# A change to a kernel

A Trainium2 kernel in raw Bass. Each change is traced through the code before it is run; then its result is given, and at the end why.

## The inputs

The reference program's inputs, by name, type and shape:

~~~text
x: float32 [4, 512, 512]
ctx_1024: float32 [4, 512, 256]
L0_xattn_in_proj_w: float32 [512, 256]
L0_xattn_conv_w: float32 [512, 4]
L0_xattn_conv_b: float32 [512]
L0_xattn_x_proj_w: float32 [48, 512]
L0_xattn_dt_proj_w: float32 [512, 16]
L0_xattn_dt_proj_b: float32 [512]
L0_xattn_A_log: float32 [512, 16]
L0_xattn_D: float32 [512]
L0_ffn_w1: float32 [2048, 512]
L0_ffn_w2: float32 [512, 2048]
L1_xattn_Wq: float32 [512, 2048]
L1_xattn_Wk: float32 [256, 2048]
L1_xattn_Wv: float32 [256, 2048]
L1_xattn_Wo: float32 [2048, 512]
L1_xattn_gq: float32 [128]
L1_xattn_gk: float32 [128]
L1_ffn_gate: float32 [8, 512]
L1_ffn_expert_bias: float32 [8]
L1_ffn_w1: float32 [8, 256, 512]
L1_ffn_w2: float32 [8, 512, 256]
L1_ffn_w3: float32 [8, 256, 512]
L1_ffn_shared_w1: float32 [256, 512]
L1_ffn_shared_w2: float32 [512, 256]
L1_ffn_shared_w3: float32 [256, 512]
~~~

## The kernel

This version passes the check below. Parts that the changes do not touch are left out, as marked.

~~~python
import concourse.bass as bass
from concourse import mybir
from contextlib import ExitStack
F32 = mybir.dt.float32
BF16 = mybir.dt.bfloat16
ALU = mybir.AluOpType
ACT = mybir.ActivationFunctionType
AX = mybir.AxisListType
RMAX = bass.bass_isa.ReduceOp.max
P = 128
B, L, DM = 4, 512, 512
NT = L // P
NC = DM // P
CD = 256
CC = CD // P
DI, DS, DC, DR = 512, 16, 4, 16
EC = DI // P
HID = 2048
HG, HK = HID // 512, HID // P
H, D = 16, 128
GH = 2
NG = H // GH
GW = GH * D
# ... lines 24 to 31 left out
TC = 8
# ... lines 33 to 39 stand in the diff
FIRST = [("A", 0), ("A", 1), ("CV", 0), ("CV", 1), ("B", 0), ("C", 0), ("TERN", 0)]
LAST = [s for s in ORDER if s[0] not in ("A", "CV", "B", "C")]
def offsets(order):
    at, out = {"px": 0, "py": 0}, {}
# ... lines 44 to 46 left out
    assert all(n % 2 == 0 for n in at.values())
    return out, {r: n // 2 for r, n in at.items()}
HALF_START = {"px": 3, "py": 0}
# ... lines 50 to 59 stand in the diff
    ctx = ExitStack()
    with ctx:
        def sb(name, shape, dt=F32):
            return ctx.enter_context(nc.sbuf_tensor(name, shape, dt))
        def sem(name):
            return ctx.enter_context(nc.semaphore(name))
# ... lines 66 to 72 stand in the diff
        ones = sb("ones", [P, P])
        tri = sb("tri", [P, E_, E_])
        minus_half = sb("minus_half", [P, 8])
        minus_magic = sb("minus_magic", [P, 1])
        eps = sb("eps", [P, 1])
# ... lines 78 to 86 left out
        kgain = sb("kgain", [P, 1])
# ... lines 88 to 95 left out
        xc = sb("xc", [P, NT, DM])
        xnT = sb("xnT", [P, NC, L])
        ctx_att = sb("ctx_att", [P, CC, L])
# ... lines 99 to 115 left out
        oT = sb("oT", [P, GH, L])
        ftmp = oT[:]
        v_sb = sb("v_sb", [P, NT, GW])
        xqT = v_sb[:].rearrange("p t w -> p (t w)").bitcast(BF16).rearrange("p (c q) -> p c q", c=NC)
        qk_raw = sb("qk_raw", [P, 2, NT, GW])
        qraw = qk_raw[:, 0]
# ... lines 122 to 125 left out
        hqm = qkT[:].rearrange("p j h q -> p (j h q)")
# ... lines 127 to 133 stand in the diff
        w_abs = qk_raw[:].rearrange("p j t w -> p (j t w)")
# ... lines 135 to 140 left out
        wk = sb("wk", [P, CC, GW])
        wq = sb("wq", [P, NC, GW])
        wv = sb("wv", [P, CC, GW])
        wo = sb("wo", [P, GH, DM])
        rden = sb("rden", [P, GH, NT])
        den = sb("den", [P, GH, NT])
# ... lines 147 to 157 stand in the diff
        ln_r = sb("ln_r", [P, 4, NT])
# ... lines 159 to 179 left out
        px = [ctx.enter_context(nc.psum_tensor(f"px{i}", [P, 512], F32)) for i in range(2)]
        pp = [ctx.enter_context(nc.psum_tensor(f"pp{i}", [P, 512], F32)) for i in range(2)]
        ps = [ctx.enter_context(nc.psum_tensor(f"ps{i}", [P, 512], F32)) for i in range(2)]
# ... lines 183 to 197 left out
        gain_step = sem("gain_step")
# ... lines 199 to 203 left out
        ctx_att_in = sem("ctx_att_in")
        px_full = [sem("px_full0"), sem("px_full1")]
        px_drained = [sem("px_drained0"), sem("px_drained1")]
# ... lines 207 to 219 left out
        hc_done = [sem("hc_done0"), sem("hc_done1")]
# ... lines 221 to 231 left out
        wk_in, wq_in, wv_in, wo_in = sem("wk_in"), sem("wq_in"), sem("wv_in"), sem("wo_in")
        pp_full = [sem("pp_full0"), sem("pp_full1")]
        pp_drained = [sem("pp_drained0"), sem("pp_drained1")]
# ... lines 235 to 245 stand in the diff
        q_scaled = sem("q_scaled")
        ds_step = [sem("ds_step0"), sem("ds_step1")]
        rden_done = sem("rden_done")
        po_full = sem("po_full")
# ... lines 250 to 269 left out
        def at(turn_, seg, j):
            halves, off = turn_
            banks, full, drained = rings[RING[seg[0]]]
            use = off[seg] + j
            return banks[use % 2][:], full[use % 2], drained[use % 2], halves[RING[seg[0]]] + use // 2 + 1
        def wait_drained(eng, turn_, seg, js):
            for j in js:
                _, _, drained, n = at(turn_, seg, j)
                eng.wait_ge(drained, n)
        def units_before(b):
# ... lines 280 to 299 stand in the diff
        def bc_of(s, g, i):
            if s is FIRST_SCAN:
# ... lines 302 to 304 left out
        def tern_at(j, i, q):
            use = OFF_FIRST[("TERN", 0)] + 5 * i + q
            return use % 2, HALF_START["px"] + 5 * j + use // 2 + 1
# ... lines 308 to 314 stand in the diff
        def for_batches(eng, turn):
            with eng.Fori(0, B - 1) as b:
# ... lines 317 to 331 left out
        def _(sp):
# ... lines 333 to 356 left out
            def bc_load(dst, in_, n):
                src = bc_dram.rearrange("(w n) l -> n w l", w=2)[n].rearrange("(o w) l -> o w l", o=1)
                sp.dma_start(dst, src.broadcast_to((P, 2, L))).then_inc(in_, 16)
            def w_load(which, g):
                name, dst, s, chunk = {"k": ("Wk", wk, wk_in, CC), "q": ("Wq", wq, wq_in, NC), "v": ("Wv", wv, wv_in, CC)}[which]
                src = dram[name].rearrange("(c p) w -> p c w", p=P)
# ... lines 363 to 391 stand in the diff
            def w_stage(r, i, which):
                if which == 1:
                    src = dram["w1"].rearrange("(r t p) d -> r p t d", t=4, p=P)[r]
                else:
                    src = dram["w2"].rearrange("(r t p) d -> r p t d", t=1, p=P)[r - HG]
                sp.dma_start(stage[i].rearrange("p (t d) -> p t d", t=4 if which == 1 else 1), src).then_inc(stage_in[i], 16)
# ... lines 398 to 403 left out
            bc_store(0, before_turns)
# ... lines 405 to 415 stand in the diff
                        bc_load(bc_first[r % 2][:, i], (bc_odd_in if r % 2 else bc_in)[i], (r + 2) * GH + i)
                    sp.wait_ge(stage_used[r % 2], r // 2 + 1)
# ... lines 418 to 442 stand in the diff
                def group(g, nxt):
                    G = b * NG + g
                    bank, n = pp_at(G, units_after(b), "Q", 1)
                    sp.wait_ge(pp_full[bank], n)
                    if nxt is not None:
# ... lines 448 to 462 stand in the diff
                        bc_load(bc[:, i], bc_in[i], g * GH + GH + i)
                if not scan:
                    sp.wait_ge(x2_done, NT * B)
                    sp.wait_ge(x3_stored, 16 * B)
# ... lines 467 to 495 left out
        def _(pool):
# ... lines 497 to 516 left out
            def rstd(kind, call):
                pool.wait_ge(ln_step, 10 * call + 9)
                nc.gpsimd.tensor_tensor(ln_r[:, kind], ln_ve[:, kind], minus_half[:, 0:NT], ALU.pow).then_inc(ln_pow, 1)
# ... lines 520 to 532 stand in the diff
                rstd(1, 3 * b + 1)
# ... lines 534 to 540 stand in the diff
                        pool.wait_ge(full, n)
                    nc.gpsimd.dma_start(s_w1, dram["s_w1T"].rearrange("(c p) m -> p c m", p=P)).then_inc(mw_in, 16)
                def expert_load(e):
                    for dst, name in ((m_w1, "m_w1T"), (m_w3, "m_w3T"), (m_w2, "m_w2T")):
                        src = dram[name].rearrange("e (c p) m -> e p c m", p=P)
                        nc.gpsimd.dma_start(dst[:, e], src[e]).then_inc(mw_in, 16)
                def group(g):
                    G = b * NG + g
# ... lines 549 to 560 left out
        def _(act):
# ... lines 562 to 566 left out
            def scan_silu(s, turn_, part_):
                for e in range(*CV_PARTS[part_]):
                    bank, full, drained, n = at(turn_, ("CV", part_), e - CV_PARTS[part_][0])
                    act.wait_ge(full, n)
                    nc.scalar.activation(u[:, e], bank, ACT.Silu, bias=conv_b[:, e:e + 1]).then_inc(drained, 1)
# ... lines 572 to 597 left out
            def decay(s, g, i):
                S = s * NG + g
                if is_first(g):
                    act.wait_ge(sp_step, 4 * s + 3)
                act.wait_ge(scan_done[i], 4 * S + 4)
                for e in range(EC):
                    nc.scalar.activation(dA[i][:, e], delta[:, e], ACT.Exp, scale=a_neg[:, e, bass.ds(g * GH + i, 1)]).then_inc(exp_done[i], 1)
# ... lines 605 to 620 left out
            def w_out(j, i, which):
# ... lines 622 to 628 left out
                for q in range(4):
                    bank, n = tern_at(j, i, q + 1)
                    act.wait_ge(px_full[bank], n)
                    if which == 1:
                        dst, src = w1t[:, q, bass.ds(r * 512, 512)], px[bank][:]
                    else:
# ... lines 635 to 680 stand in the diff
                scan_silu(0, before_turns, part_)
# ... lines 682 to 688 left out
            for i in range(GH):
                decay(0, 0, i)
# ... lines 691 to 705 stand in the diff
                turn_ = turn_of(b, off)
                def rounded(seg, j, dst):
                    bank, full, drained, n = at(turn_, seg, j)
                    act.wait_ge(full, n)
                    nc.scalar.activation(dst, bank.rearrange("p (c q) -> p c q", c=4), ACT.Identity, bias=minus_magic[:, 0:1]).then_inc(drained, 1)
                def gelu(k):
                    wait_drained(act, turn_, ("F1", k), range(2, 4))
                    nc.scalar.activation(hbuf[:, k % 2], hbuf[:, k % 2], ACT.Gelu_apprx_tanh).then_inc(gelu_done, 1)
# ... lines 714 to 730 stand in the diff
                    scan_silu(b + 1, turn_, 1)
                gelu(0)
                gelu(1)
# ... lines 734 to 740 stand in the diff
                    scan_c(b + 1, turn_)
# ... lines 742 to 765 stand in the diff
                        for i in range(2):
                            for h in range(GH):
                                k = 2 * j + i
                                nc.scalar.activation(qraw[:, k, h * D:(h + 1) * D], pp[bank][:, i * GW + h * D:i * GW + (h + 1) * D], ACT.Square,
                                                     accum_out=ss[:, h * NT + k:h * NT + k + 1]).then_inc(sq_done, 1)
# ... lines 771 to 797 left out
                    def denominators_out(h):
                        act.wait_ge(rden_done, G * GH + h + 1)
                        bank, n = d_at(turn_, g, h)
                        act.wait_ge(px_full[bank], n)
                        nc.scalar.activation(den[:, h], px[bank][:, 0:NT], ACT.Copy).then_inc(px_drained[bank], 1)
                    def decays(i):
                        if scan:
# ... lines 805 to 813 stand in the diff
                        squares(0)
# ... lines 815 to 820 stand in the diff
                    if is_first(g):
                        act.wait_ge(rms_k_done, b + 2)
# ... lines 823 to 861 left out
        def _(dve):
# ... lines 863 to 869 stand in the diff
            V.tensor_tensor(kgain[:], gains[:, 0:1], gains[:, 1:2], ALU.mult).then_inc(gain_step, 1)
            dve.wait_ge(gain_step, 1)
            V.scalar_tensor_tensor(gains[:, 2:3], kgain[:], -1.0, kgain[:], ALU.mult, ALU.max).then_inc(gain_step, 1)
            dve.wait_ge(gain_step, 2)
            V.tensor_scalar(kgain[:], kgain[:], SCALE, None, ALU.mult).then_inc(gain_step, 1)
# ... lines 875 to 916 left out
            def scans(s, g, i):
                S = s * NG + g
                for e in range(EC):
                    if e == 0:
                        dve.wait_ge(dbu_done[i], S + 1)
                    dve.wait_ge(exp_done[i], 4 * S + e + 1)
                    V.tensor_tensor_scan(hb[i][:, e], dA[i][:, e], hb[i][:, e], 0.0, ALU.mult, ALU.add).then_inc(scan_done[i], 1)
# ... lines 924 to 1001 left out
            def turn(b, off, scan):
# ... lines 1003 to 1075 left out
                normalized(2, xc, apn)
                if scan:
                    softplus_end(b + 1)
# ... lines 1079 to 1088 stand in the diff
                        e = (G * GH + h) * NT
                        dve.wait_ge(p_exp, e + 2)
                        V.tensor_tensor(dsum[:, h], pT[:, h, 0], pT[:, h, 1], ALU.add).then_inc(ds_step[h], 1)
                        for k in range(2, NT):
                            dve.wait_ge(p_exp, e + k + 1)
                            dve.wait_ge(ds_step[h], G * (NT - 1) + k - 1)
                            V.tensor_tensor(dsum[:, h], dsum[:, h], pT[:, h, k], ALU.add).then_inc(ds_step[h], 1)
                    def recip(h):
                        bank, n = d_at(turn_, g, h)
# ... lines 1098 to 1105 stand in the diff
                            times_b(b + 1, g, 0)
                            scans(b + 1, g, 0)
# ... lines 1108 to 1111 left out
                    else:
                        if scan:
                            times_b(b + 1, g, 0)
# ... lines 1115 to 1125 stand in the diff
                    key_sums(G, 1)
# ... lines 1127 to 1202 left out
        def _(pe):
            def mm(out, lhsT, rhs, first, last, **kw):
                return nc.tensor.matmul(out, lhsT, rhs, start=first, stop=last, **kw)
# ... lines 1206 to 1260 left out
            def w_turned(j, i, which):
# ... lines 1262 to 1269 left out
                for q in range(4):
                    bank, n = tern_at(j, i, q + 1)
                    pe.wait_ge(px_drained[bank], n - 1)
                    for k in range(4):
                        at = k * DM + q * P if which == 1 else (4 * q + k) * P
                        out = px[bank][:, k * P:(k + 1) * P]
                        mm(out, w_plus[i][:, at:at + P], ident_bf[:], True, False)
                        m = mm(out, w_minus[i][:, at:at + P], minus_bf[:], False, True)
                    m.then_inc(px_full[bank], 1)
# ... lines 1279 to 1310 stand in the diff
            def turn(b, off, scan):
                turn_ = turn_of(b, off)
# ... lines 1313 to 1350 left out
                def ffn1_with_turned(k, k_turned):
                    ffn2_turned(k_turned, range(0, 2))
# ... lines 1353 to 1369 stand in the diff
                    scan_conv(b + 1, turn_, 1)
                ffn1(1)
# ... lines 1372 to 1389 stand in the diff
                        bank, full = use(turn_, ("AP", 0), k)
                        for c in range(NC):
                            m = nc.tensor.transpose(bank[:, c * P:(c + 1) * P], xn[:, k, c * P:(c + 1) * P], ident[:])
                        m.then_inc(full, 1)
                    wait_drained(pe, turn_, ("AP", 0), range(2, 4))
                def pp_use(G, kind, j):
                    bank, n = pp_at(G, units_after(b), kind, j)
                    pe.wait_ge(pp_drained[bank], n)
                    return bank
                def out_proj(g, k0, h):
                    G = b * NG + g
# ... lines 1401 to 1409 stand in the diff
                        pe.wait_ge(wq_in, 16 * G + 16)
                        bank = pp_use(G, "Q", j)
                        for i in range(2):
                            k = 2 * j + i
# ... lines 1414 to 1419 stand in the diff
                        for k in range(NT):
                            m = nc.tensor.transpose(pp[bank][:, k * P:(k + 1) * P], qraw[:, k, h * D:(h + 1) * D], ident[:])
                        m.then_inc(pp_full[bank], 1)
# ... lines 1423 to 1428 stand in the diff
                        if use >= 2:
# ... lines 1430 to 1436 stand in the diff
                            m.then_inc(po_full, 1)
                    def denominators(h):
                        pe.wait_ge(ds_step[h], (G + 1) * (NT - 1))
                        bank, n = d_at(turn_, g, h)
                        pe.wait_ge(px_drained[bank], n - 1)
                        for k in range(NT):
                            m = mm(px[bank][:, k:k + 1], dsum[:, h, k * P:(k + 1) * P], ones[:, 0:1], True, True)
                        m.then_inc(px_full[bank], 1)
                    if is_first(g):
# ... lines 1446 to 1459 stand in the diff
                    scores(0, 2)
# ... lines 1461 to 1553 left out
                xt_turned(0, 0, k)
# ... lines 1555 to 1561 stand in the diff
# ... lines 1562 to 1589 left out
~~~

## The check

Each version is built for the chip and then run in the instruction-level simulator with its race detector on. The run must end, and the outputs must be finite and agree with the reference within bounds. A version can fail by a data race, a semaphore race, a deadlock, NaN or inf, wrong values, a read of memory that it has not written, or a refusal by the build. The simulator fills memory that was never written with NaN and refuses most reads of bytes that still belong to an earlier tile.

## Change 1, to the kernel above

~~~diff
--- before.py
+++ after.py
@@ -33,7 +33,7 @@
 assert TC == NG == 2 * HG
 RING = {"F1": "px", "F2": "px", "W": "px", "POST": "px", "TERN": "px",
         "A": "py", "CV": "py", "XQ": "py", "B": "py", "F2T": "py", "C": "py", "AP": "py"}
-SEG_SIZE = {"A": 2, "XQ": 4, "F1": 4, "B": 2, "F2T": 4, "F2": 1, "C": 4, "AP": 4, "W": NG * (NT * GH + GH), "POST": 4, "TERN": 5 * TC}
+SEG_SIZE = {"A": 2, "XQ": 4, "F1": 4, "B": 2, "F2T": 4, "F2": 1, "C": 4, "AP": 4, "W": NG * (3 * 2 + GH), "POST": 4, "TERN": 5 * TC}
 CV_PARTS = [(0, 3), (3, EC)]
 ORDER = [("A", 0), ("POST", 0), ("A", 1), ("CV", 0), ("XQ", 0), ("F1", 0), ("CV", 1), ("F1", 1), ("B", 0), ("F2T", 0), ("F1", 2),
          ("F2", 0), ("C", 0), ("F2T", 1), ("F1", 3), ("F2", 1), ("F2T", 2), ("F2", 2), ("F2T", 3), ("F2", 3), ("AP", 0), ("W", 0)]
@@ -50,10 +50,12 @@
 OFF_FIRST, HALF_FIRST = offsets(FIRST)
 OFF_LOOP, HALF_LOOP = offsets(ORDER)
 OFF_LAST, HALF_LAST = offsets(LAST)
-U_FIRST, U_TURN = 12, 4
 U_ALL = B * NG
-KV_OFF = {"K": 0, "V": 2, "KT": 4}
-KV_HALF = 3
+U_TURN = 2
+G_FIRST = NG - U_TURN
+U_FIRST = G_FIRST * (B - 1)
+K_OFF = {"KT": 0, "SS": 2}
+K_HALF = 2
 PP_OFF = {"Q": 0, "QT": 2}
 PP_HALF = 2
 def program(nc, t):
@@ -66,7 +68,6 @@
         bc_dram = nc.dram_tensor("bc_dram", (2 * DS, L), F32).ap()
         x3_dram = nc.dram_tensor("x3_dram", (B, L, DM), F32).ap()
         kt_dram = nc.dram_tensor("kt_dram", (U_ALL, P, GH, L), F32).ap()
-        v_dram = nc.dram_tensor("v_dram", (U_ALL, P, NT, GW), F32).ap()
         ident = sb("ident", [P, P])
         ident_bf = sb("ident_bf", [P, P], BF16)
         minus_bf = sb("minus_bf", [P, P], BF16)
@@ -127,7 +128,7 @@
         qkT_bf = hqm.bitcast(BF16)
         dsum = sb("dsum", [P, 2, L])
         ctx_ssm = dsum
-        kraw = dsum[:].rearrange("p s q -> p (s q)").rearrange("p (t w) -> p t w", t=NT)
+        k_sq = dsum
         stage = [hbuf[:, i] for i in range(2)]
         w_plus = [qkT_bf[:, 0:HID], oT[:].rearrange("p h q -> p (h q)").bitcast(BF16)]
         w_minus = [qkT_bf[:, HID:2 * HID], xqT.rearrange("p c q -> p (c q)")]
@@ -147,11 +148,11 @@
         ss = sb("ss", [P, GH * NT])
         ssv = sb("ssv", [P, GH * NT])
         rms = sb("rms", [P, GH * NT])
-        ss_k = sb("ss_k", [P, GH * NT])
         ssv_k = sb("ssv_k", [P, U_ALL * GH * NT])
         rms_k = sb("rms_k", [P, U_ALL * GH * NT])
-        stages_first = (wo[:, :, :], wq[:, :, :])
-        stages_turn = (xnT[:, 0:GH, :], xnT[:, GH:2 * GH, :].rearrange("p c q -> p (c q)").rearrange("p (t w) -> p t w", t=NT))
+        k_stage_first = [wo[:, :, :], wq[:].rearrange("p c w -> p (c w)").rearrange("p (h q) -> p h q", h=GH)]
+        k_stage_turn = [xnT[:, 0:GH, :], xnT[:, GH:2 * GH, :]]
+        k_stage_end = qraw.rearrange("p t w -> p (t w)").rearrange("p (h q) -> p h q", h=GH)
         ln_st = sb("ln_st", [P, 4, NT, 6])
         ln_mv = sb("ln_mv", [P, 4, NT, 2])
         ln_ve = sb("ln_ve", [P, 4, NT])
@@ -235,11 +236,13 @@
         ps_full = [sem("ps_full0"), sem("ps_full1")]
         p_exp = sem("p_exp")
         sq_done = sem("sq_done")
-        kt_in, v_in = sem("kt_in"), sem("v_in")
-        k_stored, v_stored = sem("k_stored"), sem("v_stored")
-        k_rows = sem("k_rows")
+        kt_in = sem("kt_in")
+        k_stored = sem("k_stored")
         k_squares = sem("k_squares")
-        k_means = sem("k_means")
+        v_full = [sem("v_full0"), sem("v_full1")]
+        v_out = [sem("v_out0"), sem("v_out1")]
+        o2_full = [sem("o2_full0"), sem("o2_full1")]
+        o2_added = [sem("o2_added0"), sem("o2_added1")]
         rms_k_done = sem("rms_k_done")
         ssv_done = sem("ssv_done")
         rms_done = sem("rms_done")
@@ -280,20 +283,24 @@
             return b * U_TURN + U_FIRST
         def units_after(b):
             return U_ALL if isinstance(b, int) and b == B - 1 else b * U_TURN + (U_FIRST + U_TURN)
-        def kv_at(U, groups, kind, j):
-            use = KV_OFF[kind] + j
-            return use % 2, U * KV_HALF + groups * PP_HALF + use // 2 + 1
+        def k_at(U, groups, kind, j):
+            use = K_OFF[kind] + j
+            return use % 2, U * K_HALF + groups * PP_HALF + use // 2 + 1
         def pp_at(G, units, kind, j):
             use = PP_OFF[kind] + j
-            return use % 2, units * KV_HALF + G * PP_HALF + use // 2 + 1
-        W_HALF = NT // 2 * GH + 1
+            return use % 2, units * K_HALF + G * PP_HALF + use // 2 + 1
+        W_HALF = 4
         def w_at(turn_, g, k, h):
             halves, off = turn_
-            assert off[("W", 0)] % 2 == 0
-            return k % 2, halves["px"] + off[("W", 0)] // 2 + g * W_HALF + 1 + k // 2 * GH + h + 1
+            assert off[("W", 0)] % 2 == 0 and (k < 2 or h == GH - 1)
+            return k % 2, halves["px"] + off[("W", 0)] // 2 + g * W_HALF + 1 + k // 2 + h + 1
         def d_at(turn_, g, h):
             halves, off = turn_
             return h, halves["px"] + off[("W", 0)] // 2 + g * W_HALF + 1
+        def unit_at(b, i):
+            if isinstance(b, int) and b == B - 1:
+                return units_before(b) + i, b * NG + i
+            return units_before(b) + i, b * NG + (G_FIRST + i)
         def turn_of(b, off):
             return {r: HALF_START[r] + HALF_FIRST[r] + b * HALF_LOOP[r] for r in rings}, off
         before_turns = (HALF_START, OFF_FIRST)
@@ -308,7 +315,7 @@
         block = ctx.enter_context(nc.Block())
         dram = t
         def round_units(r):
-            return [3 * (r // 2)] if r % 2 == 0 else [3 * (r // 2) + 1, 3 * (r // 2) + 2]
+            return [(n, n // G_FIRST * NG + n % G_FIRST) for n in ((0, 1, 2), (3, 4), (5, 6), (7, 8), (9, 10), (11, 12), (13, 14), (15, 16, 17))[r]]
         def each_batch(turn):
             for b in range(B):
                 turn(b, OFF_LOOP if b < B - 1 else OFF_LAST, b < B - 1)
@@ -363,29 +370,19 @@
                 sp.dma_start(dst[:], src[:, :, bass.ds(g * GW, GW)]).then_inc(s, 16)
             def ctx_load(b):
                 sp.dma_start(ctx_att[:], dram["ctxT"][b].rearrange("(c p) l -> p c l", p=P)).then_inc(ctx_att_in, 16)
-            def kv_dma(U, groups, stages, ctx_next=None):
-                bank, n = kv_at(U, groups, "K", 1)
-                sp.wait_ge(pp_full[bank], n)
-                if U + 1 < U_ALL:
-                    w_load("k", (U + 1) % NG)
-                bank, n = kv_at(U, groups, "V", 1)
-                sp.wait_ge(pp_full[bank], n)
-                if U + 1 < U_ALL:
-                    w_load("v", (U + 1) % NG)
+            def k_dma(n, G, groups, stage, g_next, ctx_next=None):
+                bank, at_ = k_at(n, groups, "KT", 1)
+                sp.wait_ge(pp_full[bank], at_)
+                if g_next is not None:
+                    w_load("k", g_next)
                 if ctx_next is not None:
                     ctx_load(ctx_next)
-                for j in range(2):
-                    bank, n = kv_at(U, groups, "V", j)
-                    sp.wait_ge(pp_drained[bank], n + 1)
-                sp.dma_start(v_dram[U], stages[1]).then_inc(v_stored, 16)
                 for h in range(GH):
-                    bank, n = kv_at(U, groups, "KT", h)
-                    sp.wait_ge(pp_drained[bank], n + 1)
-                sp.dma_start(kt_dram[U], stages[0]).then_inc(k_stored, 16)
-            def kv_load(G):
+                    bank, at_ = k_at(n, groups, "KT", h)
+                    sp.wait_ge(pp_drained[bank], at_ + 1)
+                sp.dma_start(kt_dram[G], stage).then_inc(k_stored, 16)
+            def kt_load(G):
                 sp.dma_start(kT, kt_dram[G]).then_inc(kt_in, 16)
-            def v_load(G):
-                sp.dma_start(v_sb[:], v_dram[G]).then_inc(v_in, 16)
             def wo_load(g):
                 src = dram["Wo"].rearrange("(g h p) d -> g p h d", h=GH, p=P)
                 sp.dma_start(wo[:], src[g]).then_inc(wo_in, 16)
@@ -405,11 +402,13 @@
             for i in range(GH):
                 bc_load(bc_first[1][:, i], bc_odd_in[i], GH + i)
             ctx_load(0)
-            for w in "kv":
-                w_load(w, 0)
+            w_load("k", 0)
+            w_load("v", 0)
             for r in range(TC):
-                for U in round_units(r):
-                    kv_dma(U, 0, stages_first, 1 if U == NG - 1 or U == U_FIRST - 1 else None)
+                for n, G in round_units(r):
+                    ends = n % G_FIRST == G_FIRST - 1
+                    k_dma(n, G, 0, k_stage_first[n % 2], G_FIRST if n == U_FIRST - 1 else (n + 1) % G_FIRST,
+                          (G // NG + 1) % (B - 1) if ends else None)
                 if r + 2 < TC:
                     for i in range(GH):
                         sp.wait_ge(hc_done[i], r + 2)
@@ -418,25 +417,22 @@
                     w_stage(r + 2, r % 2, 1 if r + 2 < HG else 2)
             sp.wait_ge(k_stored, 16 * U_FIRST)
             wo_load(0)
-            sp.wait_ge(v_stored, 16 * U_FIRST)
             w_load("q", 0)
             def x3_load(b, par):
                 sp.dma_start(x3[par][:], x3_dram[b].rearrange("(t p) d -> p t d", p=P)).then_inc(x3_in[par], 16)
             def turn(b, off, scan):
                 turn_ = turn_of(b, off)
-                units = range(units_before(b), units_after(b))
-                for U in units:
-                    kv_dma(U, b * NG, stages_turn, (b + 4) // 2 if scan and U == units[-1] else None)
-                    if scan and U == units[0]:
+                count = U_TURN if scan else NG
+                for i in range(count):
+                    n, G = unit_at(b, i)
+                    g_next = (G_FIRST + 1 if i == 0 else 0 if b == B - 2 else G_FIRST) if scan else i + 1 if i + 1 < count else None
+                    k_dma(n, G, b * NG, k_stage_end if i == count - 1 else k_stage_turn[i % 2], g_next)
+                    if scan and i == 0:
                         bc_store(b + 1, turn_)
                 sp.wait_ge(k_stored, 16 * units_after(b))
-                sp.wait_ge(v_stored, 16 * units_after(b))
                 _, full, _, n = at(turn_, ("F2T", NT - 1), 3)
                 sp.wait_ge(full, n)
-                kv_load(b * NG)
-                _, full, _, n = at(turn_, ("F1", NT - 1), HG - 1)
-                sp.wait_ge(full, n)
-                v_load(b * NG)
+                kt_load(b * NG)
                 if scan:
                     sp.wait_ge(x2_done, NT * b + NT)
                     sp.dma_start(xs[:], dram["x"][b + 1].rearrange("(t p) d -> p t d", p=P)).then_inc(x_in, 16)
@@ -448,15 +444,18 @@
                         w_load("q", nxt)
                     elif not scan:
                         sp.dma_start(s_w3, dram["s_w3T"].rearrange("(c p) m -> p c m", p=P)).then_inc(sw_in, 16)
+                    sp.wait_ge(v_full[1], G + 1)
+                    if nxt is not None:
+                        w_load("v", nxt)
                     if not is_first(g):
                         bank, n = w_at(turn_, g - 1, NT - 1, GH - 1)
                         sp.wait_ge(px_full[bank], n)
                         wo_load(g)
                     if not (isinstance(g, int) and g == NG - 1):
                         sp.wait_ge(ps_full[1], (G + 1) * (GH * NT // 2))
-                        kv_load(G + 1)
-                        sp.wait_ge(po_full, (G + 1) * GH)
-                        v_load(G + 1)
+                        kt_load(G + 1)
+                    elif scan:
+                        ctx_load(b + 1)
                 def next_bc(g):
                     for i in range(GH):
                         sp.wait_ge(hc_done[i], (b + 1) * NG + g + 2)
@@ -520,13 +519,22 @@
             def row_rms(G):
                 pool.wait_ge(ssv_done, G + 1)
                 nc.gpsimd.tensor_tensor(rms[:], ssv[:], minus_half[:, 0:NT * GH], ALU.pow).then_inc(rms_done, 1)
-            def key_rms(first, end):
-                pool.wait_ge(k_means, end)
-                at = slice(first * GH * NT, end * GH * NT)
-                nc.gpsimd.tensor_tensor(rms_k[:, at], ssv_k[:, at], minus_half[:, 0:1].broadcast_to((P, (end - first) * GH * NT)),
-                                        ALU.pow).then_inc(rms_k_done, 1)
+            def key_rms(b, end, groups, cols):
+                for h in range(GH):
+                    bank, n = k_at(end - 1, groups, "SS", h)
+                    pool.wait_ge(pp_drained[bank], n + 1)
+                dst, src = cols(rms_k), cols(ssv_k)
+                half = minus_half[:, 0:1].rearrange("p (o n) -> p o n", o=1).broadcast_to(tuple(src.shape))
+                nc.gpsimd.tensor_tensor(dst, src, half, ALU.pow).then_inc(rms_k_done, 1)
+            def first_columns(t):
+                return t[:, 0:(B - 1) * NG * GH * NT].rearrange("p (b n) -> p b n", b=B - 1)[:, :, 0:G_FIRST * GH * NT]
+            def turn_columns(b):
+                def cols(t):
+                    first = 0 if b == B - 1 else G_FIRST
+                    return t[:].rearrange("p (b n) -> p b n", b=B)[:, b:b + 1, first * GH * NT:NG * GH * NT]
+                return cols
             rstd(0, 0)
-            key_rms(0, U_FIRST)
+            key_rms(0, U_FIRST, 0, first_columns)
             def turn(b, off, scan):
                 if scan:
                     diagonals(b + 1)
@@ -534,7 +542,7 @@
                 rstd(2, 3 * b + 2)
                 if scan:
                     log_error(b + 1)
-                key_rms(units_before(b), units_after(b))
+                key_rms(b, units_after(b), b * NG, turn_columns(b))
                 if not scan:
                     for i in range(2, 4):
                         _, full, _, n = at(turn_of(B - 1, OFF_LAST), ("POST", 0), i)
@@ -635,46 +643,24 @@
                         dst = w2t[:, 4 * q:4 * q + 4, bass.ds((r - HG) * P, P)]
                         src = px[bank][:].rearrange("p (k d) -> p k d", k=4)
                     nc.scalar.activation(dst, src, ACT.Copy).then_inc(px_drained[bank], 1)
-            def kv_out(U, groups, stages):
-                first = isinstance(U, int) and U == 0
-                for j in range(2):
-                    bank, n = kv_at(U, groups, "K", j)
-                    act.wait_ge(pp_full[bank], n)
-                    nc.scalar.activation(kraw[:, 2 * j:2 * j + 2, :].rearrange("p t w -> p (t w)"), pp[bank][:], ACT.Copy).then_inc(k_rows, 1)
-                    act.wait_ge(k_rows, U * 2 + j + 1)
-                    if j == 0 and not first:
-                        act.wait_ge(k_means, U)
-                    for i in range(2):
-                        for h in range(GH):
-                            k = 2 * j + i
-                            slot = pp[bank][:, i * GW + h * D:i * GW + (h + 1) * D]
-                            m = nc.scalar.activation(slot, slot, ACT.Square, accum_out=ss_k[:, h * NT + k:h * NT + k + 1])
-                            if i * GH + h < 3:
-                                m.then_inc(k_squares, 1)
-                            else:
-                                m.then_inc(pp_drained[bank], 1)
-                act.wait_ge(k_squares, U * 6 + 6)
-                for j in range(2):
-                    bank, n = kv_at(U, groups, "K", j)
-                    act.wait_ge(pp_drained[bank], n + 1)
-                if first:
+            def k_out(n, G, groups, stage):
+                start = isinstance(n, int) and n == 0
+                for h in range(GH):
+                    bank, at_ = k_at(n, groups, "KT", h)
+                    act.wait_ge(pp_full[bank], at_)
+                    nc.scalar.activation(k_sq[:, h], pp[bank][:], ACT.Square).then_inc(k_squares, 1)
+                    if start:
+                        act.wait_ge(gain_step, 3)
+                    if h == 0 and not (isinstance(n, int) and n < 2):
+                        act.wait_ge(k_stored, n * 16 - 16)
+                    nc.scalar.activation(stage[:, h], pp[bank][:], ACT.Copy, scale=kgain[:, 0:1]).then_inc(pp_drained[bank], 1)
+                if start:
                     act.wait_ge(const_set, 4)
-                nc.scalar.activation(ssv_k[:, bass.ds(U * (GH * NT), GH * NT)], ss_k[:], ACT.Identity, bias=eps[:, 0:1],
-                                     scale=1.0 / D).then_inc(k_means, 1)
-                for j in range(2):
-                    bank, n = kv_at(U, groups, "V", j)
-                    act.wait_ge(pp_full[bank], n)
-                    if j == 0 and not first:
-                        act.wait_ge(v_stored, U * 16)
-                    nc.scalar.activation(stages[1][:, 2 * j:2 * j + 2, :].rearrange("p t w -> p (t w)"), pp[bank][:], ACT.Copy).then_inc(pp_drained[bank], 1)
                 for h in range(GH):
-                    bank, n = kv_at(U, groups, "KT", h)
-                    act.wait_ge(pp_full[bank], n)
-                    if first:
-                        act.wait_ge(gain_step, 3)
-                    elif h == 0:
-                        act.wait_ge(k_stored, U * 16)
-                    nc.scalar.activation(stages[0][:, h], pp[bank][:], ACT.Copy, scale=kgain[:, 0:1]).then_inc(pp_drained[bank], 1)
+                    bank, at_ = k_at(n, groups, "SS", h)
+                    act.wait_ge(pp_full[bank], at_)
+                    nc.scalar.activation(ssv_k[:, bass.ds(G * (GH * NT) + h * NT, NT)], pp[bank][:, 0:NT], ACT.Identity, bias=eps[:, 0:1],
+                                         scale=1.0 / D).then_inc(pp_drained[bank], 1)
             scan_a(0, before_turns)
             act.wait_ge(const_in, 16 * 15)
             for part_ in range(2):
@@ -691,15 +677,11 @@
             d_times_u(0)
             for r in range(TC):
                 j, odd, which = r // 2, r % 2, 1 if r < HG else 2
-                units = round_units(r)
                 w_sums(j, odd, which)
-                kv_out(units[0], 0, stages_first)
-                if r + 1 < TC:
-                    decay(0, r + 1, 0)
-                for U in units[1:]:
-                    kv_out(U, 0, stages_first)
-                if r + 1 < TC:
-                    decay(0, r + 1, 1)
+                for i, (n, G) in enumerate(round_units(r)):
+                    k_out(n, G, 0, k_stage_first[n % 2])
+                    if i < GH and r + 1 < TC:
+                        decay(0, r + 1, i)
                 w_out(j, odd, which)
             gate_silu(0, 0)
             def turn(b, off, scan):
@@ -714,17 +696,18 @@
                 def hq_out(k):
                     for j in range(4):
                         rounded(("F2T", k), j, hqT[:, k % 2, 4 * j:4 * j + 4, :])
-                U0 = units_before(b)
-                def kv_outs(first, end):
+                count = U_TURN if scan else NG
+                def k_outs(first, end):
                     for i in range(first, end):
-                        kv_out(U0 + i, b * NG, stages_turn)
+                        k_out(*unit_at(b, i), b * NG, k_stage_end if i == count - 1 else k_stage_turn[i % 2])
                 if scan:
                     act.dma_start(ctx_ssm[:], dram["ctxT"][b + 1].rearrange("(c p) l -> p c l", p=P)).then_inc(ctx_ssm_in, 16)
                     scan_a(b + 1, turn_)
-                    scan_silu(b + 1, turn_, 0)
                 for i in range(GH):
                     act.wait_ge(hc_done[i], b * NG + (NG + 1))
-                kv_outs(0, 1 if scan else 2)
+                k_outs(0, 1 if scan else 2)
+                if scan:
+                    scan_silu(b + 1, turn_, 0)
                 for k in range(NT):
                     rounded(("XQ", 0), k, xqT[:, :, k * P:(k + 1) * P])
                 if scan:
@@ -734,7 +717,7 @@
                 if scan:
                     scan_b(b + 1, turn_)
                 else:
-                    kv_outs(2, 3)
+                    k_outs(2, 3)
                 hq_out(0)
                 gelu(2)
                 if scan:
@@ -742,24 +725,29 @@
                 hq_out(1)
                 gelu(3)
                 hq_out(2)
-                kv_outs(*((1, 2) if scan else (3, 5)))
+                if not scan:
+                    k_outs(3, 5)
                 if scan:
                     softplus_abs(turn_)
                 hq_out(3)
-                kv_outs(*((2, 3) if scan else (5, 7)))
+                if not scan:
+                    k_outs(5, 7)
                 if scan:
                     softplus_exp(b + 1)
                     softplus_ln(b + 1)
-                kv_outs(*((3, 4) if scan else (7, 8)))
+                k_outs(count - 1, count)
                 def xn_out():
-                    act.wait_ge(k_stored, units_after(b) * 16)
-                    act.wait_ge(v_stored, units_after(b) * 16)
+                    act.wait_ge(k_stored, units_after(b) * 16 - 16)
                     for k in range(NT):
                         bank, full, drained, n = at(turn_, ("AP", 0), k)
                         act.wait_ge(full, n)
                         nc.scalar.activation(xnT[:, :, k * P:(k + 1) * P], bank.rearrange("p (c q) -> p c q", c=NC), ACT.Copy).then_inc(drained, 1)
                 def group(g):
                     G = b * NG + g
+                    def v_rows_out():
+                        for j in range(2):
+                            act.wait_ge(v_full[j], G + 1)
+                            nc.scalar.activation(v_sb[:, 2 * j:2 * j + 2, :].rearrange("p t w -> p (t w)"), ps[j][:], ACT.Copy).then_inc(v_out[j], 1)
                     def squares(j):
                         bank, n = pp_at(G, units_after(b), "Q", j)
                         act.wait_ge(pp_full[bank], n)
@@ -805,9 +793,11 @@
                             decay(b + 1, g, i)
                     if is_first(g):
                         xn_out()
+                        act.wait_ge(k_stored, units_after(b) * 16)
                         squares(0)
                         squares(1)
                         mean_squares()
+                        v_rows_out()
                         decays(0)
                     else:
                         decays(0)
@@ -815,6 +805,7 @@
                         decays(1)
                         squares(1)
                         mean_squares()
+                        v_rows_out()
                     q_out()
                     for h in range(GH):
                         qT_out(h)
@@ -863,7 +854,7 @@
             for s, n in ((px_full[0], HALF_START["px"]), (px_full[1], HALF_START["px"]), (px_drained[0], HALF_START["px"]),
                          (px_drained[1], HALF_START["px"]), (pp_drained[0], 1), (pp_drained[1], 1), (scan_done[0], 4), (scan_done[1], 4), (y_added, 2),
                          (x3_stored, 16), (xo_done, 1), (out_stored[0], 16), (out_stored[1], 16), (silu_done, 1), (hid_done, 2), (abs_done, 1),
-                         (hc_done[0], 1), (hc_done[1], 1), (rden_done, GH)):
+                         (hc_done[0], 1), (hc_done[1], 1), (rden_done, GH), (o2_added[0], 1), (o2_added[1], 1)):
                 dve.sem_inc(s, n)
             V = nc.vector
             dve.wait_ge(const_in, 16 * 15)
@@ -1079,10 +1070,15 @@
                 def add_out(g, k0, h):
                     dve.wait_ge(rden_done, (b * NG + g) * GH + GH + h + 1)
                     for k in range(k0, k0 + 2):
-                        bank, n = w_at(turn_, g, k, h)
-                        dve.wait_ge(px_full[bank], n)
-                        V.scalar_tensor_tensor(xc[:, k], px[bank][:], rden[:, h, k:k + 1], xc[:, k],
-                                               ALU.mult, ALU.add).then_inc(px_drained[bank], 1)
+                        if k0 and h == 0:
+                            dve.wait_ge(o2_full[k % 2], b * NG + g + 1)
+                            V.scalar_tensor_tensor(xc[:, k], ps[k % 2][:], rden[:, h, k:k + 1], xc[:, k],
+                                                   ALU.mult, ALU.add).then_inc(o2_added[k % 2], 1)
+                        else:
+                            bank, n = w_at(turn_, g, k, h)
+                            dve.wait_ge(px_full[bank], n)
+                            V.scalar_tensor_tensor(xc[:, k], px[bank][:], rden[:, h, k:k + 1], xc[:, k],
+                                                   ALU.mult, ALU.add).then_inc(px_drained[bank], 1)
                 def group(g):
                     G = b * NG + g
                     def key_sums(G, h):
@@ -1098,8 +1094,11 @@
                         dve.wait_ge(px_drained[bank], n)
                         if not is_first(g):
                             for k in range(2, NT):
-                                w_bank, n = w_at(turn_, g - 1, k, h)
-                                dve.wait_ge(px_drained[w_bank], n)
+                                if h == 0:
+                                    dve.wait_ge(o2_added[k % 2], G + 1)
+                                else:
+                                    w_bank, n = w_at(turn_, g - 1, k, h)
+                                    dve.wait_ge(px_drained[w_bank], n)
                         V.reciprocal(rden[:, h], den[:, h]).then_inc(rden_done, 1)
                     if is_first(g):
                         if scan:
@@ -1115,11 +1114,10 @@
                         add_out(g - 1, 0, 0)
                         if scan:
                             times_b(b + 1, g, 1)
+                            scans(b + 1, g, 0)
                         add_out(g - 1, 0, 1)
                         add_out(g - 1, 2, 0)
                         add_out(g - 1, 2, 1)
-                        if scan:
-                            scans(b + 1, g, 0)
                         key_sums(G, 0)
                         if scan:
                             scans(b + 1, g, 1)
@@ -1279,32 +1277,25 @@
             pe.wait_ge(ud_done, EC)
             for e in range(EC):
                 mm(y_first[e][:], ident[:], u[:, e], True, True)
-            def kv_rows(U, groups, kind, j, w):
-                bank, n = kv_at(U, groups, kind, j)
-                pe.wait_ge(pp_drained[bank], n)
-                for i in range(2):
-                    k = 2 * j + i
+            def k_unit(n, groups, loads):
+                pe.wait_ge(ctx_att_in, loads * 16)
+                pe.wait_ge(wk_in, n * 16 + 16)
+                for h in range(GH):
+                    bank, at_ = k_at(n, groups, "KT", h)
+                    pe.wait_ge(pp_drained[bank], at_)
                     for c in range(CC):
-                        m = mm(pp[bank][:, i * GW:(i + 1) * GW], ctx_att[:, c, k * P:(k + 1) * P], w[:, c], c == 0, c == CC - 1)
-                m.then_inc(pp_full[bank], 1)
-            def kv(U, groups, loads):
-                pe.wait_ge(ctx_att_in, loads * 16)
-                pe.wait_ge(wk_in, U * 16 + 16)
-                for j in range(2):
-                    kv_rows(U, groups, "K", j, wk)
-                pe.wait_ge(wv_in, U * 16 + 16)
-                for j in range(2):
-                    kv_rows(U, groups, "V", j, wv)
-                pe.wait_ge(k_rows, U * 2 + 2)
+                        m = mm(pp[bank][:], wk[:, c, h * D:(h + 1) * D], ctx_att[:, c], c == 0, c == CC - 1)
+                    m.then_inc(pp_full[bank], 1)
                 for h in range(GH):
-                    bank, n = kv_at(U, groups, "KT", h)
-                    pe.wait_ge(pp_drained[bank], n)
+                    bank, at_ = k_at(n, groups, "SS", h)
+                    pe.wait_ge(pp_drained[bank], at_)
+                    pe.wait_ge(k_squares, n * GH + h + 1)
                     for k in range(NT):
-                        m = nc.tensor.transpose(pp[bank][:, k * P:(k + 1) * P], kraw[:, k, h * D:(h + 1) * D], ident[:])
+                        m = mm(pp[bank][:, k:k + 1], k_sq[:, h, k * P:(k + 1) * P], ones[:, 0:1], True, True)
                     m.then_inc(pp_full[bank], 1)
             for r in range(TC):
-                for U in round_units(r):
-                    kv(U, 0, U // NG + 1)
+                for n, G in round_units(r):
+                    k_unit(n, 0, G // NG + 1)
                 for i in range(GH):
                     y_sum(r, i)
                 w_turned(r // 2, r % 2, 1 if r < HG else 2)
@@ -1353,17 +1344,21 @@
                     ffn1(k, range(0, 2))
                     ffn2_turned(k_turned, range(2, 4))
                     ffn1(k, range(2, 4))
-                U0 = units_before(b)
-                def kvs(first, end):
+                count = U_TURN if scan else NG
+                def ks(first, end):
                     for i in range(first, end):
-                        kv(U0 + i, b * NG, b + 3)
+                        k_unit(unit_at(b, i)[0], b * NG, b + B)
+                for i in range(2):
+                    pe.wait_ge(o2_added[i], b * NG + 1)
                 if scan:
                     scan_a(b + 1, turn_, 0)
                     scan_a(b + 1, turn_, 1)
+                    ks(0, 1)
                 scan_end(b, turn_)
                 if scan:
                     scan_conv(b + 1, turn_, 0)
-                kvs(0, 1 if scan else 2)
+                else:
+                    ks(0, 2)
                 in_quant()
                 ffn1(0)
                 if scan:
@@ -1372,18 +1367,20 @@
                 if scan:
                     scan_b(b + 1, turn_)
                 else:
-                    kvs(2, 3)
+                    ks(2, 3)
                 ffn1_with_turned(2, 0)
                 ffn2(0, 0, 4)
                 if scan:
                     scan_c(b + 1, turn_)
                 ffn1_with_turned(3, 1)
                 ffn2_with_turned(1)
-                kvs(*((1, 2) if scan else (3, 5)))
+                if not scan:
+                    ks(3, 5)
                 ffn2_with_turned(2)
-                kvs(*((2, 3) if scan else (5, 7)))
+                if not scan:
+                    ks(5, 7)
                 ffn2(3, 0, 4)
-                kvs(*((3, 4) if scan else (7, 8)))
+                ks(count - 1, count)
                 def xn_turned():
                     for k in range(NT):
                         pe.wait_ge(apn, NT * b + k + 1)
@@ -1401,9 +1398,12 @@
                     pe.wait_ge(wo_in, 16 * G + 16)
                     pe.wait_ge(o_copied, G * GH + h + 1)
                     for k in range(k0, k0 + 2):
-                        bank, n = w_at(turn_, g, k, h)
-                        pe.wait_ge(px_drained[bank], n - 1)
-                        mm(px[bank][:], oT[:, h, k * P:(k + 1) * P], wo[:, h], True, True).then_inc(px_full[bank], 1)
+                        if k0 and h == 0:
+                            mm(ps[k % 2][:], oT[:, h, k * P:(k + 1) * P], wo[:, h], True, True).then_inc(o2_full[k % 2], 1)
+                        else:
+                            bank, n = w_at(turn_, g, k, h)
+                            pe.wait_ge(px_drained[bank], n - 1)
+                            mm(px[bank][:], oT[:, h, k * P:(k + 1) * P], wo[:, h], True, True).then_inc(px_full[bank], 1)
                 def group(g):
                     G = b * NG + g
                     def q_rows(j):
@@ -1414,6 +1414,14 @@
                             for c in range(NC):
                                 m = mm(pp[bank][:, i * GW:(i + 1) * GW], xnT[:, c, k * P:(k + 1) * P], wq[:, c], c == 0, c == NC - 1)
                         m.then_inc(pp_full[bank], 1)
+                    def v_rows(j):
+                        pe.wait_ge(ctx_att_in, b * 16 + 16 * B)
+                        pe.wait_ge(wv_in, G * 16 + 16)
+                        for i in range(2):
+                            k = 2 * j + i
+                            for c in range(CC):
+                                m = mm(ps[j][:, i * GW:(i + 1) * GW], ctx_att[:, c, k * P:(k + 1) * P], wv[:, c], c == 0, c == CC - 1)
+                        m.then_inc(v_full[j], 1)
                     def q_turned(h):
                         pe.wait_ge(q_scaled, G * (NT * GH - 2) + NT + 2 * h)
                         bank = pp_use(G, "QT", h)
@@ -1423,6 +1431,8 @@
                     def scores(h, k):
                         if k == 0:
                             pe.wait_ge(kt_in, G * 16 + 16)
+                            pe.wait_ge(o2_added[0], G + 1)
+                            pe.wait_ge(o2_added[1], G + 1)
                             bank, n = pp_at(G, units_after(b), "QT", h)
                             pe.wait_ge(pp_drained[bank], n + 1)
                         use = h * NT + k
@@ -1430,7 +1440,8 @@
                             pe.wait_ge(p_exp, G * (GH * NT) + use - 1)
                         mm(ps[use % 2][:], kT[:, h, k * P:(k + 1) * P], qT[:, h], True, True).then_inc(ps_full[use % 2], 1)
                     def values(h, k):
-                        pe.wait_ge(v_in, G * 16 + 16)
+                        for j in range(2):
+                            pe.wait_ge(v_out[j], G + 1)
                         pe.wait_ge(p_exp, G * (GH * NT) + h * NT + k + 1)
                         m = mm(o_bank[h][:], v_sb[:, k, h * D:(h + 1) * D], pT[:, h, k], k == 0, k == NT - 1)
                         if k == NT - 1:
@@ -1446,14 +1457,21 @@
                         xn_turned()
                         q_rows(0)
                         q_rows(1)
+                        v_rows(0)
+                        v_rows(1)
+                        q_turned(0)
                     else:
                         q_rows(0)
                         out_proj(g - 1, 0, 0)
                         q_rows(1)
+                        v_rows(0)
+                        v_rows(1)
                         out_proj(g - 1, 0, 1)
+                        for j in range(2):
+                            pe.wait_ge(v_out[j], G + 1)
                         out_proj(g - 1, 2, 0)
+                        q_turned(0)
                         out_proj(g - 1, 2, 1)
-                    q_turned(0)
                     q_turned(1)
                     scores(0, 0)
                     scores(0, 1)
@@ -1555,7 +1573,8 @@
             pe.wait_ge(mw_in, 16 * (3 * E_ + 1))
             pe.wait_ge(sw_in, 32)
             for i in range(2):
-                pe.wait_ge(pp_drained[i], B * NG * (KV_HALF + PP_HALF) + 1)
+                pe.wait_ge(pp_drained[i], B * NG * (K_HALF + PP_HALF) + 1)
+                pe.wait_ge(o2_added[i], B * NG + 1)
                 pe.wait_ge(px_drained[i], turn_of(B - 1, OFF_LAST)[0]["px"] + HALF_LAST["px"])
             for_pairs(pe, batch)
 def kernel(**inputs):
~~~

### Trace

1. Diff in order.
- W segment size: NG*8.
- Constants: U_FIRST=18, U_TURN=2, G_FIRST=6, K_OFF, K_HALF=2.
- v_dram goes; kraw becomes k_sq on dsum.
- Stages: k_stage_first (wo, wq), k_stage_turn (xnT halves), k_stage_end (qraw).
- Semaphores: v_in, v_stored, k_rows and k_means go; v_full, v_out, o2_full, o2_added arrive.
- k_at, pp_at, w_at, unit_at, round_units: new counts.
- SP: k_dma, kt_load, wv and ctx_att loads inside groups.
- Pool: key_rms over column ranges.
- ACT: k_out, v_rows_out, waits on k_stored.
- DVE: o2_added primed, add_out reads ps, scans moved.
- PE: k_unit, v_rows, a quarter of out_proj into ps, closing waits.

2. Unit numbering. round_units covers n=0..17, mapped to G=0..5, 8..13, 16..21. Turns 0, 1, 2 take n=18..23 with G=6,7, 14,15, 22,23. Turn 3 takes n=24..31 with G=24..31. Total 32, every kt_dram slot written once. `units_after(3)`=32.

3. pp ring. KT uses 0,1 and SS uses 2,3 give two uses per bank. At n=0, KT waits drained 1 (primed), SS waits 2, which KT's Copy supplies. Unit 1 waits 3. After all units and groups, 32*(2+2)+1 matches the last wait. The counts agree.

4. px ring. Per group and bank there is one denominator use, then k<2 with h=0,1, then k>=2 with h=1. `1 + k // 2 + h + 1` gives 2, 3 and 4. W_HALF=4, and 64 uses over two banks are 32 halves. It closes.

5. wk and ctx_att. wk is loaded for n+1 after KT 1 of n is full; n=17 loads group 6, turn 0 loads 7 then 6, and turn 2 ends with 0. ctx_att loads: batch 0, then at n=5, 11, 17 batches 1, 2, 0. That makes four, matching `b + B` at b=0. The last group of turns 0, 1 and 2 adds b+1 behind `v_full[1]`, so turn 3 sees seven loads. SS reads k_sq, not ctx_att, so a load after KT is safe.

6. k_sq on dsum. Could Square of unit n overwrite rows SS of n-1 still reads? ACT waits for pp_full of unit n's KT, issued on PE after those SS matmuls; the Trainium skill's TensorE page says matmuls complete in program order. The ctx_ssm alias is read by scan_a, which PE issues before ks(0,1), so the same fact covers it. ones, k_sq and the fp32 PSUM output are legal operands.

7. ps banks. v_rows(0) in group G writes ps[0]. The former scores were read by exp, and PE waited on p_exp in values. A former o2 was added before scores, which waits o2_added >= G+1. Priming 1 plus G additions gives G+1. At a batch start PE waits b*8+1. o2 writes wait v_out >= G+1. In a first group scores(0,0) has no direct v_out wait, but waits on QT's drain, and ACT issues v_rows_out before qT_out in its strict FIFO. Closed.

8. v_sb. values waits for both v_out; the overwrite in G follows v_full, issued after group G-1's values on PE. wv's reload waits v_full[1]. No cycle shows: PE needs v_out before the third out_proj, ACT reaches v_rows_out after Q squares, whose inputs PE has already issued. The moved scans(0) needs decays(0), first in the ACT group.

9. key_rms reads only the columns produced: three batches of 48, then 16, or 64 in turn 3. It waits both SS drains of the last unit. The shapes match.

10. k_stored. The old wait was `act.wait_ge(k_stored, U * 16)` before reusing a stage: all earlier stores complete. The new line is `act.wait_ge(k_stored, n * 16 - 16)`. At n=2, stage wo is rewritten and the threshold is 16, intended to mean store 0. Which stores can be issued then? SP issues store 0 after the drains of unit 0, and store 1 after the drains of unit 1. Between them stand only pp_full and pp_drained waits, loads and, between rounds, hc_done, stage waits; none is on k_stored.

11. Does anything else serialise the two? ACT at n=1 skips the k_stored wait because of `n < 2`. Unit 1 writes the other stage, so its drains need nothing from store 0. ACT issues unit 1's Copies, SP issues store 1, then ACT reaches n=2 and waits for 16. Both stores increment one k_stored by up to 16. Eight engine completions of store 0 and eight of store 1 also make 16. The Trainium skill's DMA page states this case: two DMAs in flight on one semaphore can satisfy a wait before the earlier has landed, and DMAs from one queue are not FIFO in completion.

12. A middle trip: n=10 waits for 144, meaning stores 0..8, while store 9 may be in flight. At n=9 ACT waited only for 128, stores 0..7, so stores 8 and 9 may overlap. In a turn, `act.wait_ge(k_stored, units_after(b) * 16 - 16)` in xn_out has the same form: 304 in turn 0. The full waits, 16*18 on SP and 16*units_after before squares, are exact. The two ps semaphores are split per bank; k_stored is not split per stage.

13. Consequence: ACT's Copy into wo at n=2 can be admitted by store 1's increments while store 0 still reads wo. The values might come out right on a schedule where store 0 lands first, but the wait itself can be met by different increments.

14. Weighing. Counts, banks and v/o2 handshakes close. The defect is the k_stored wait one store behind, first met in round 0 at n=2, before any turn. The forecast is a semaphore race, with an underlying data race on the stage as the companion form. The remaining doubt is whether the detector treats stores on one SP queue as ordered; the skill says they are not.

Verdict before the run: it fails with a semaphore race (chance of passing: 15 in 100).

### Result

The version failed with a data race.

~~~text
RaceCondition: Single-core race (core 0)
READ(xc) without proper synchronization with prior op WRITE(xc) which is DVE instruction #320, but this READ is only synchronized with DVE instructions through #318.
Prior Instruction I-3439 : DVE TensorScalarPtr wait:S[o2_full0]>=R[DVE_tmp_3436] out=[dt.float32@xc_set+1024:[[2048, 128], [1, 512]]] in=[dt.float32@ps0_set:[[512, 128], [1, 512]], dt.float32@rden_set+2:[[8, 128], [1, 1]], dt.float32@xc_set+1024:[[2048, 128], [1, 512]]] op0=AluOpType.mult reverse0=False op1=AluOpType.add reverse1=False apply_transpose=False is_tensor_scalar_addr=False is_scalar_tensor_tensor=True is_tensor_tensor_scan=False negate_second_output=False  update:S[o2_added0]++1
Current Instruction I-3446 : DVE TensorScalarPtr wait:S[px_full0]>=R[DVE_tmp_3443] out=[dt.float32@xc_set+1024:[[2048, 128], [1, 512]]] in=[dt.float32@px0_set:[[512, 128], [1, 512]], dt.float32@rden_set+6:[[8, 128], [1, 1]], dt.float32@xc_set+1024:[[2048, 128], [1, 512]]] op0=AluOpType.mult reverse0=False op1=AluOpType.add reverse1=False apply_transpose=False is_tensor_scalar_addr=False is_scalar_tensor_tensor=True is_tensor_tensor_scan=False negate_second_output=False  update:S[px_drained0]++1
~~~

## Trying a fix

The message names two DVE adds into the same rows, `xc_set+1024`, which is `xc[:, 2]`. I-3439 is the `h == 0` add from `ps[0]`: it waits on `o2_full0`, writes those rows and increments `o2_added0`. I-3446 is the `h == 1` add from `px[0]`: it reads the rows after waiting only on `px_full0`. Before the change both products used one px bank, so PE's `px_drained` wait for `n - 1` made the second product follow the first add. The `if k0 and h == 0` branches in `out_proj` and `add_out` break that chain for k = 2 and 3: `n - 1` now names the drain of `k < 2, h = 1`. Nothing the second add waits for includes the first add's completion. DVE can wait for it itself. With one priming increment and one per group, that is `o2_added[k % 2]` at `b * NG + g + 2`. Waiting in `add_out` covers both banks and every call, without holding PE back.

~~~diff
--- before.py
+++ after.py
@@ -1076,4 +1076,6 @@
                                                    ALU.mult, ALU.add).then_inc(o2_added[k % 2], 1)
                         else:
+                            if k0:
+                                dve.wait_ge(o2_added[k % 2], b * NG + g + 2)
                             bank, n = w_at(turn_, g, k, h)
                             dve.wait_ge(px_full[bank], n)
~~~

The awaited increment belongs to an earlier add in DVE's own order, so the wait adds no cycle. Its count is exact: 2 in group 0, 33 in group 31. The second add's `px_drained` then also implies the first add for later readers of `xc`. The k < 2 adds keep their px chain. The main doubts are a hidden fault in the last turn's eight units or left-out lines, and the early `k_stored` waits of steps 10 to 13, which this run had passed without a report. Chance of passing: 72 in 100.

The patched version failed with a semaphore race.

~~~text
SemaphoreRace: Activation (I-2114) waits for semaphore $168 k_stored >= 496, which can be met by SP (I-566) (incremented it to 496) and also by SP (I-570) (incremented it to 512): on hardware the wait may pass after either.
~~~

### A second try, on top of the first

The run shows the first fault gone; another, of the form in steps 10 to 13, now shows. The new message names ACT's wait for `k_stored >= 496`. That is `units_after(b) * 16 - 16` in `xn_out` for the last turn: 32 * 16 - 16, meant to cover stores 0 to 30. SP instruction I-566 brings the count to 496, and I-570, the store of unit 31, brings it to 512. Unit 31's drains waited only for `n * 16 - 16` = 480, so its store may run beside store 30. Its increments are ordered neither after this wait nor after the counted ones, and could stand in for them while store 30 still reads `xnT`. `xn_out` can wait for every issued store. `k_out` has the same one-behind count on the shared semaphore. Waiting there for `n * 16` orders each store after those before it.

~~~diff
--- before.py
+++ after.py
@@ -653,5 +653,5 @@
                         act.wait_ge(gain_step, 3)
                     if h == 0 and not (isinstance(n, int) and n < 2):
-                        act.wait_ge(k_stored, n * 16 - 16)
+                        act.wait_ge(k_stored, n * 16)
                     nc.scalar.activation(stage[:, h], pp[bank][:], ACT.Copy, scale=kgain[:, 0:1]).then_inc(pp_drained[bank], 1)
                 if start:
@@ -738,5 +738,5 @@
                 k_outs(count - 1, count)
                 def xn_out():
-                    act.wait_ge(k_stored, units_after(b) * 16 - 16)
+                    act.wait_ge(k_stored, units_after(b) * 16)
                     for k in range(NT):
                         bank, full, drained, n = at(turn_, ("AP", 0), k)
~~~

Each count now equals all stores issued: 32 at unit 2, 496 at unit 31, 512 in the last `xn_out`. The next store needs a drain behind the wait, so no uncounted increment can meet it. No cycle appears, because SP issues store n - 1 from drains ACT has already given, and the waits ahead of it on SP, `hc_done` and those in `bc_store` among them, need nothing that ACT has still to issue. The stages, their addresses and all ring counts stay. What remains is a third fault near the end or in left-out lines. Chance of passing: 80 in 100.

The patched version passed the check.

The run confirms that both reported races are gone; the patched version was not run on a chip. The `add_out` wait cures the first, and the exact counts cure the second. Neither `k_stored` hunk was tested alone, and `n * 16` in `k_out` may add more order than needed: Copies no longer overlap the previous store. "orders each store after those before it" is false for store 1, since `n < 2` skips the wait.

## Why change 1 failed

A DVE read of bytes that an earlier DVE instruction wrote needs a semaphore chain or an explicit drain, which is the rule that the race report applies; queue order is neither. Before the change, the h=0 drain, PE's wait for it and the h=1 fill formed that chain for all four `xc[:, k]`.

The second rule: an increment that a wait did not count and that could stand in for a counted one is safe only when it is ordered after the wait or after the increments that the wait counted. The old `U * 16` waits counted every store issued. In `k_out`, one count less let the last store in beside its predecessor; in `xn_out`, it let that store's increments meet a wait meant for the predecessor.

On a chip, the Trainium skill's Vector page reports measured stale same-engine reads without a semaphore, but one intervening DVE op removed them. The k=3 add stands between, so harm from the first fault is unlikely here (not run). By the skill's DMA page, two stores in flight on one semaphore are a real hazard.

The trace in hindsight. Step 7 examined who overwrites ps, and step 4 only counted px uses, ending "It closes". Neither asked what the removed h=0 use of px had ordered: the two successive adds into `xc[:, k]`. No step followed xc. Placing `.then_inc(o2_added[k % 2], 1)` beside the next add's lone `dve.wait_ge(px_full[bank], n)`, and recounting PE's `n - 1`, would have shown it. Step 14's claim that the v/o2 handshakes close is therefore false.

Step 10 holds, and step 12 named the `xn_out` form that the second run reported. The report fell in the last turn and not in turn 0, and the printed lines do not settle step 12's example there: SP runs `bc_store` between stores 18 and 19, and its body is left out. Step 14 placed the defect first at n=2, but both runs got past that wait. Step 13's overwrite of wo at n=2 leaves out one order: the wk load for unit 2 is queued behind store 0, and PE waits for it before unit 2. Within each ring shared by the two DMAs, that load's write comes after store 0's read, so step 13's overwrite cannot happen there. The last turn queues no wk load behind store 30, so that order is missing there. The shared count had to be judged wait by wait.

To carry over. When one accumulation step moves to another bank and semaphore, recheck every read-modify-write of the accumulator on the same engine: the old bank's drain-and-fill chain may have been all that ordered successive adds. When a wait on a shared DMA semaphore is lowered by one transfer, ask at each such wait what orders the uncounted transfer's increments after the wait or after the increments that it counts.
